# A change to a kernel

A Trainium2 kernel in raw Bass. Each change is traced through the code before it is run; then its result is given, and at the end why.

## The inputs

From the reference program:

~~~python
kernel_name = 'mk_flamingo_gated_d1_seqx_r4_6d3a7f'
~~~

The reference program's inputs, by name, type and shape:

~~~text
x: float32 [16, 128, 256]
ctx_1024: float32 [16, 128, 256]
g_xattn: float32 [1]
g_ffn: float32 [1]
L0_xattn_Wq: float32 [256, 256]
L0_xattn_Wk: float32 [256, 256]
L0_xattn_Wv: float32 [256, 256]
L0_xattn_Wo: float32 [256, 256]
L0_ffn_w1: float32 [1024, 256]
L0_ffn_conv_w: float32 [1024, 1, 3]
L0_ffn_conv_b: float32 [1024]
L0_ffn_w2: float32 [256, 1024]
~~~

## The kernel

This version passes the check below. Parts that the changes do not touch are left out, as marked.

~~~python
from contextlib import ExitStack
import concourse.bass as bass
from concourse import mybir
F32 = mybir.dt.float32
F32R = mybir.dt.float32r
BF16 = mybir.dt.bfloat16
F16 = mybir.dt.float16
ALU = mybir.AluOpType
ACT = mybir.ActivationFunctionType
AX = mybir.AxisListType
P = 128
NB = 16
D = 256
KD = D // P
NH = 16
DH = D // NH
HID = 1024
NC_ = HID // P
NG = 4
GH = NH // NG
ROW = P // NG
NP = 2
PG = NG // NP
SB = 4
GT = SB * P
NGRP = NB // SB
NT = NC_ * NGRP
HB = 4
EPS_LN = 1e-5
EPS_Q = 1e-5
QMAX = 127.0
WARM = 10
CB = 4
VB = 3
PIECES = 4
ROUND = 12582912.0
ROUND16 = 1536.0
TILES = {s: [2 * (s - SB - 2), 2 * (s - SB - 2) + 1] for s in range(SB + 2, NB)}
SUMS_STEP = SB + 3
FIRST_LATE = 20
LATE = {v: FIRST_LATE + 4 + v for v in range(8)}
LAST = NB - SB
FOLDED = (NGRP - 1) * NC_
OPENED = {v: [v + 4] for v in range(LAST - 4)}
OPENED.update({LAST - 3: [LAST, LAST + 1], LAST - 2: [LAST + 2], LAST - 1: [LAST + 3]})
ZQ = 4
def wait(eng, sem, value):
    if value > 0:
        eng.wait_ge(sem, value)
def seq(i):
    return 0 <= i < NB
def build(nc, x, ctxT, wqT, wkT, wvT, woT, w1T, w2T, cwb, gates, out):
    with ExitStack() as stack:
        def sb(name, shape, dt=F32):
            return stack.enter_context(nc.sbuf_tensor(name, shape, dt))
        def ps(name, cols):
            return stack.enter_context(nc.psum_tensor(name, [P, cols], F32))
        def sem(name):
            return stack.enter_context(nc.semaphore(name))
# ... lines 60 to 98 left out
        QT = [sb(f"QT{i}", [P, KD * P]) for i in range(2)]
        KT = [sb(f"KT{i}", [P, KD * 2 * P]) for i in range(3)]
        Qs = sb("Qs", [P, KD * 2 * P])
        V = [sb(f"V{i}", [P, NH * ROW]) for i in range(VB)]
        smax = sb("smax", [P, KD * P])
        prob = [sb(f"prob{i}", [P, PG * GH * P]) for i in range(NP)]
        U = sb("U", [P, GH * P])
# ... lines 106 to 135 left out
        ps_h = ps("ps_h", 512)
# ... lines 137 to 178 left out
        int_done, xq_ready, xq_done = sem("int_done"), sem("xq_ready"), sem("xq_done")
        total_done, mean1_done, squares_done, ones_done, ident16_done, sh1_done, sh2_done = sem("total_done"), sem("mean1_done"), sem("squares_done"), sem("ones_done"), sem("ident16_done"), sem("sh1_done"), sem("sh2_done")
        h_ready, raw_done, scaled_gp, scaled_dve, tap1_done, tap0_done, conv_done, z_done = (
            sem("h_ready"), sem("raw_done"), sem("scaled_gp"), sem("scaled_dve"), sem("tap1_done"), sem("tap0_done"),
            sem("conv_done"), sem("z_done"))
        zT_ready, zmax_step, zs_done, zdeq_done, zq_done, zqT_ready, zqT_done, f_ready, res_done = (
            sem("zT_ready"), sem("zmax_step"), sem("zs_done"), sem("zdeq_done"), sem("zq_done"),
            sem("zqT_ready"), sem("zqT_done"), sem("f_ready"), sem("res_done"))
        stored = sem("stored")
        block = stack.enter_context(nc.Block())
        def y_tile(T):
            G, c = divmod(T, NC_)
            return y[:, G * SB * HID:(G + 1) * SB * HID].rearrange("p (s c n) -> p c s n", s=SB, c=NC_)[:, c]
        def by_sequence(tile):
            return tile.rearrange("p (s n) -> p s n", n=P)
        def last_half(half, d):
            return half[:, :].rearrange("p (k n) -> p k n", n=GT)[:, :, (d - LAST) * P:(d - LAST + 1) * P]
        def late_bank(T):
            return ps_late[T % 2]
        def first_max(n, pair):
            return ps_score if n == 0 and pair == 0 else ps_max
        def on_gp(T):
            return T % 2 == 0 and T < FIRST_LATE
        def gp_tiles(T):
            return (min(T, FIRST_LATE) + 1) // 2
        def dve_tiles(T):
            return min(T, FOLDED) - gp_tiles(T)
        def loaded(i):
            return 16 * (i // CB + 1)
        @block.sync
        def _(sp):
            def load_x(i):
                sp.dma_start(xres[:, i * D:(i + 1) * D], x[i * P:(i + 1) * P, :]).then_inc(x_in[i], 16)
            def load_c(i):
                wait(sp, v_ready, i - CB + 1)
                sp.dma_start(cin[i % CB][:, :], ctxT[i * P:(i + 1) * P, :]).then_inc(c_in[i % CB], 16)
            tiled = "(k p) n -> p k n"
            def load_w(dst, src, k, done):
                sp.dma_start(dst[:, :].rearrange("p (k n) -> p k n", k=k), src.rearrange(tiled, p=P)).then_inc(done, 16)
            load_c(0)
            load_w(wk, wkT, KD, wk_in)
            load_x(0)
            load_w(wv, wvT, KD, wv_in)
            load_w(wq, wqT, KD, wq_in)
            load_x(1)
            load_c(1)
            sp.dma_start(gate_row[:, :], gates).then_inc(gate_in, 16)
            load_x(2)
            load_c(2)
            load_w(w1f, w1T, KD, w1_in)
            load_x(3)
            load_c(3)
            load_w(w2f, w2T, NC_, w2_in)
            load_w(wo, woT, KD, wo_in)
            sp.dma_start(conv[:, :], cwb).then_inc(small_in, 16)
            for i in range(4, NB):
                load_x(i)
                load_c(i)
            for v in range(NB):
                sp.wait_ge(res_done, v + 1)
                sp.dma_start(out[v * P:(v + 1) * P, :], xres[:, v * D:(v + 1) * D]).then_inc(stored, 16)
            sp.wait_ge(stored, 16 * NB)
        @block.gpsimd
        def _(gp):
            gp.memset(ident[:, :], 0.0).then_inc(ident_zero, 1)
            gp.memset(minus_half[:, :], -0.5).then_inc(const_done, 1)
            gp.memset(ones16[:, :], 1.0).then_inc(half_const, 1)
            gp.memset(shift16[:, :], -ROUND16 / P).then_inc(half_const, 1)
            gp.wait_ge(ident_zero, 1)
            gp.affine_select(out=ident[:, :], in_=ident[:, :], compare_op=ALU.not_equal, fill=1.0, base=0,
                             pattern=[[-1, P]], channel_multiplier=1).then_inc(ident_done, 1)
            gp.wait_ge(const_done, 1)
            def x_mean(i):
                gp.wait_ge(total_done, i - 1)
                gp.tensor_scalar(minus_mean[:, :], x_total[:, :], -1.0 / D, None, ALU.mult).then_inc(mean1_done, 1)
            def norm1(i):
                if i < 2:
                    gp.wait_ge(mv1_done, i + 1)
                    gp.tensor_scalar(var1[:, :], mv1[:, 1:2], EPS_LN, None, ALU.add).then_inc(var1_done, 1)
                else:
                    gp.wait_ge(squares_done, i - 1)
                    gp.tensor_scalar(var1[:, :], x_squares[:, :], 1.0 / D, EPS_LN, ALU.mult, ALU.add).then_inc(var1_done, 1)
                gp.wait_ge(var1_done, i + 1)
                wait(gp, xn_done, i)
                gp.tensor_tensor(rstd1[:, :], var1[:, :], minus_half[:, :], ALU.pow).then_inc(rstd1_done, 1)
                gp.wait_ge(rstd1_done, i + 1)
                if i < 2:
                    gp.tensor_scalar(shift1[:, :], mv1[:, 0:1], rstd1[:, :], -1.0, ALU.mult, ALU.mult).then_inc(sh1_done, 1)
                else:
                    gp.tensor_scalar(shift1[:, :], minus_mean[:, :], rstd1[:, :], 1.0, ALU.mult, ALU.mult).then_inc(sh1_done, 1)
                gp.wait_ge(sh1_done, i + 1)
                wait(gp, xT_ready, i - 1)
                gp.tensor_scalar(xn[i % 2][:, :], xres[:, i * D:(i + 1) * D], rstd1[:, :], shift1[:, :],
                                 ALU.mult, ALU.add).then_inc(xn_done, 1)
            def norm2(d):
                gp.wait_ge(mv2_done, d + 1)
                gp.tensor_scalar(var2[:, :], mv2[:, 1:2], EPS_LN, None, ALU.add).then_inc(var2_done, 1)
                gp.wait_ge(var2_done, d + 1)
                wait(gp, xn2_done, d)
                gp.tensor_tensor(rstd2[:, :], var2[:, :], minus_half[:, :], ALU.pow).then_inc(rstd2_done, 1)
                gp.wait_ge(rstd2_done, d + 1)
                gp.tensor_scalar(shift2[:, :], mv2[:, 0:1], rstd2[:, :], -1.0, ALU.mult, ALU.mult).then_inc(sh2_done, 1)
                gp.wait_ge(sh2_done, d + 1)
                gp.tensor_scalar(xn2[:, :], xres[:, d * D:(d + 1) * D], rstd2[:, :], shift2[:, :],
                                 ALU.mult, ALU.add).then_inc(xn2_done, 1)
            def round1(d):
                gp.wait_ge(qrec_done, d + 1)
                wait(gp, xq_ready, d)
                gp.tensor_scalar(xn2[:, :], xn2[:, :], qa[:, 2:3], ROUND, ALU.mult, ALU.add).then_inc(round_done, 1)
                gp.wait_ge(round_done, d + 1)
                if d >= LAST:
                    gp.tensor_scalar(qa[:, 3:4], qa[:, 1:2], w_mean[:, 0:1], None, ALU.mult).then_inc(scaled_step, 1)
                    gp.wait_ge(scaled_step, d - LAST + 1)
                    gp.tensor_scalar(xs[:, :], xn2[:, :], -ROUND, qa[:, 3:4], ALU.add, ALU.mult).then_inc(int_done, 1)
                    return
                gp.tensor_scalar(xq[:, :], xn2[:, :], -ROUND, 1.0, ALU.add, ALU.mult).then_inc(int_done, 1)
            def dequantise(T):
                G = T // NC_
                gp.wait_ge(raw_done, gp_tiles(T) + 1)
                gp.wait_ge(xq_done, 2 * SB * (G + 1))
                wait(gp, conv_done, T - HB + 1)
                gp.tensor_tensor(hid[T % HB][:, :], raw[:, :], deq[:, G * GT:(G + 1) * GT],
                                 ALU.mult).then_inc(scaled_gp, 1)
            def quantise2(v):
                gp.wait_ge(zs_done, v + 1)
                if 0 <= v - 3 <= len(LATE):
                    gp.wait_ge(conv_done, FIRST_LATE + v + 1)
                wait(gp, zqT_ready, v - ZQ + 1)
                gp.tensor_scalar(zq[v % ZQ][:, :], z[v], zmax[:, 4 * v + 2:4 * v + 3], ROUND16,
                                 ALU.mult, ALU.add).then_inc(zq_done, 1)
                gp.tensor_scalar(zdeq[:, v:v + 1], zmax[:, 4 * v + 1:4 * v + 2], w_deq[:, 0:1], None,
                                 ALU.mult).then_inc(zdeq_done, 1)
            norm1(0)
            norm1(1)
            x_mean(2)
            for s in range(NB):
                if seq(s - 2):
                    norm2(s - 2)
                    if s < NB - 1:
                        round1(s - 2)
                for T in TILES.get(s, ()):
                    if on_gp(T):
                        dequantise(T)
                if s == NB - 1:
                    round1(s - 2)
                if seq(s + 2):
                    norm1(s + 2)
                if seq(s + 3):
                    gp.wait_ge(sh1_done, s + 3)
                    x_mean(s + 3)
            gp.wait_ge(deq_done, 1)
            norm2(NB - 2)
            quantise2(0)
            round1(NB - 2)
            norm2(NB - 1)
            quantise2(1)
            round1(NB - 1)
            for v in range(2, NB):
                quantise2(v)
        @block.tensor
        def _(pe):
            def keep_busy(count, bank):
                for i in range(count):
                    pe.matmul(bank[:, 0:P], ident[:, :], ident[:, :], start=True, stop=True)
            def x_transpose(n):
                pe.wait_ge(xn_done, n + 1)
                wait(pe, x1_done, n - 2)
                for t in range(KD):
                    mm = pe.transpose(ps_xT[:, t * P:(t + 1) * P], xn[n % 2][:, t * P:(t + 1) * P], ident[:, :])
                mm.then_inc(xT_ready, 1)
            def project_k(n):
                pe.wait_ge(c_in[n % CB], loaded(n))
                if n == 1:
                    pe.wait_ge(k_done, 1)
                else:
                    wait(pe, v_done, n)
                for t in range(KD):
                    for k in range(KD):
                        mm = pe.matmul(ps_k[:, t * P:(t + 1) * P], wk[:, k * D + t * P:k * D + (t + 1) * P],
                                       cin[n % CB][:, k * P:(k + 1) * P], start=(k == 0), stop=(k == KD - 1))
                mm.then_inc(k_ready, 1)
            def project_v(n):
                pe.wait_ge(k_done, max(n + 1, 2))
                if n == 1:
                    pe.wait_ge(v_done, 1)
                for k in range(KD):
                    mm = pe.matmul(ps_v, cin[n % CB][:, k * P:(k + 1) * P], wv[:, k * D:(k + 1) * D],
                                   start=(k == 0), stop=(k == KD - 1))
                mm.then_inc(v_ready, 1)
            def project_q(n):
                pe.wait_ge(xT_done, n + 1)
                for t in range(KD):
                    for k in range(KD):
                        mm = pe.matmul(ps_q[:, t * P:(t + 1) * P], wq[:, k * D + t * P:k * D + (t + 1) * P],
                                       xnT[:, k * P:(k + 1) * P], start=(k == 0), stop=(k == KD - 1))
                mm.then_inc(q_ready, 1)
            def max_transpose(b):
                pe.wait_ge(max_done, NP * (b + 1))
                for t in range(KD):
                    mm = pe.transpose(ps_maxT[:, t * P:(t + 1) * P], smax[:, t * P:(t + 1) * P], ident[:, :])
                mm.then_inc(mT_ready, 1)
            def row_stage(b, pair):
                n = b + 1
                if n == 0:
                    pe.wait_ge(k_done, 1)
                if pair == 0:
                    if seq(b):
                        pe.wait_ge(shift_done, b + 1)
                    if seq(n):
                        pe.wait_ge(q_done, n + 1)
                else:
                    if seq(b):
                        pe.wait_ge(exp_done, NP * b + 1)
                    if 0 < n < NB:
                        pe.wait_ge(max_done, NP * n + 1)
                into = first_max(n, 1 - pair)
                for j in range(GH):
                    if seq(b):
                        for i in range(PG):
                            g = PG * pair + i
                            rows = slice(g * ROW, (g + 1) * ROW)
                            mm = pe.matmul(ps_score[:, i * 512 + j * P:i * 512 + (j + 1) * P],
                                           KT[b % 3][rows, j * P:(j + 1) * P], Qs[rows, j * P:(j + 1) * P],
                                           start=True, stop=True)
                            if j == GH - 1:
                                mm.then_inc(score_ready, 1)
                    if seq(n) and j % 2 == 0:
                        t = j // 2
                        for i in range(PG):
                            g = PG * (1 - pair) + i
                            rows = slice(g * ROW, (g + 1) * ROW)
                            mm = pe.matmul(into[:, i * 512 + t * 2 * P:i * 512 + (t + 1) * 2 * P],
                                           QT[n % 2][rows, t * P:(t + 1) * P],
                                           KT[n % 3][rows, t * 2 * P:(t + 1) * 2 * P], start=True, stop=True)
                            if t == KD - 1:
                                mm.then_inc(max_ready, 1)
            def weigh(a):
                pe.wait_ge(exp_done, NP * (a + 1))
                for j in range(GH):
                    for g in range(NG):
                        h = GH * g + j
                        mm = pe.matmul(ps_av[g * ROW:(g + 1) * ROW, j * P:(j + 1) * P],
                                       V[a % VB][:, h * ROW:(h + 1) * ROW],
                                       prob[g // PG][:, (g % PG * GH + j) * P:(g % PG * GH + j + 1) * P],
                                       start=True, stop=True)
                        if j == GH - 1:
                            mm.then_inc(av_ready, 1)
            def unweighted_transpose(a):
                pe.wait_ge(U_done, a + 1)
                for j in range(GH):
                    mm = pe.transpose(ps_uT[:, j * P:(j + 1) * P], U[:, j * P:(j + 1) * P], ident[:, :])
                mm.then_inc(uT_ready, 1)
            def att_transpose(a):
                pe.wait_ge(att_done, a + 1)
                for t in range(KD):
                    mm = pe.transpose(ps_aT[:, t * P:(t + 1) * P], att[:, t * P:(t + 1) * P], ident[:, :])
                mm.then_inc(aT_ready, 1)
            def project_out(a):
                pe.wait_ge(aT_done, a + 1)
                for t in range(KD):
                    mm = pe.matmul(ps_o, attT[:, t * P:(t + 1) * P], wo[:, t * D:(t + 1) * D],
                                   start=(t == 0), stop=(t == KD - 1))
                mm.then_inc(o_ready, 1)
            def int_transpose(d, tiles_before):
                pe.wait_ge(int_done, d + 1)
                if d >= LAST:
                    pe.wait_ge(v_done, NB)
                    wait(pe, xq_done, 2 * d if d > LAST else 0)
                    if d == NB - 1:
                        pe.wait_ge(zqT_done, 1)
                    for k in range(KD):
                        mm = pe.transpose(ps_xsT[:, k * P:(k + 1) * P], xs[:, k * P:(k + 1) * P], ident[:, :])
                    mm.then_inc(xq_ready, 1)
                    return
                if d == SUMS_STEP - 3:
                    pe.wait_ge(sum2_done, 1)
                wait(pe, scaled_dve, dve_tiles(tiles_before))
                for k in range(KD):
                    pe.transpose(ps_xqT[:, k * P:(k + 1) * P], xq[:, k * P:(k + 1) * P], ident16[:, :])
                pe.transpose(ps_deq, qa[:, 1:2].broadcast_to([P, P]), ident[:, :]).then_inc(xq_ready, 1)
            def w2_column_sums():
                pe.wait_ge(w2q_done, PIECES)
                pe.wait_ge(half_const, 2)
                pe.wait_ge(ident_h_done, 1)
                pe.wait_ge(xq_done, 2 * SB)
                pe.wait_ge(raw_done, gp_tiles(TILES[SUMS_STEP][0]))
                pe.wait_ge(scaled_dve, dve_tiles(TILES[SUMS_STEP][0]))
                for c in range(NC_):
                    mm = pe.matmul(ps_w2sum, ones16[:, :], w2q[:, c * D:(c + 1) * D],
                                   start=(c == 0), stop=(c == NC_ - 1))
                mm.then_inc(sum2_ready, 1)
            def hidden(T, ints_before):
                G, c = divmod(T, NC_)
                if T >= FOLDED:
                    pe.wait_ge(w1r_done, 2)
                    pe.wait_ge(xq_done, 2 * NB)
                    pe.wait_ge(scaled_dve, dve_tiles(T))
                    pe.wait_ge(x1_done, NB)
                    wait(pe, conv_done, T - 1)
                    for k in range(KD):
                        for half in (xsT_hi, xsT_lo):
                            mm = pe.matmul(late_bank(T)[:, :], w1r[:, k * HID + c * P:k * HID + (c + 1) * P],
                                           half[:, k * GT:(k + 1) * GT],
                                           start=(k == 0 and half is xsT_hi), stop=(k == KD - 1 and half is xsT_lo))
                    mm.then_inc(h_ready, 1)
                    return
                if T % 2:
                    wait(pe, raw_done if on_gp(T - 1) else scaled_dve,
                         gp_tiles(T) if on_gp(T - 1) else dve_tiles(T))
                else:
                    wait(pe, scaled_dve, dve_tiles(T))
                    pe.wait_ge(xq_done, 2 * min(ints_before, LAST))
                for k in range(KD):
                    mm = pe.matmul(ps_h[:, :], w1q[:, k * HID + c * P:k * HID + (c + 1) * P],
                                   xqT[:, k * LAST * P + G * GT:k * LAST * P + (G + 1) * GT],
                                   start=(k == 0), stop=(k == KD - 1))
                mm.then_inc(h_ready, 1)
            def step(s, between=lambda: None):
                b, n, a, d = s, s + 1, s - 1, s - 2
                tiles = TILES.get(s, ())
                if seq(d):
                    project_out(d)
                if seq(n):
                    project_v(n)
                if seq(a):
                    weigh(a)
                if seq(n):
                    x_transpose(n)
                max_transpose(b)
                if s == SUMS_STEP:
                    w2_column_sums()
                elif seq(d - 1):
                    int_transpose(d - 1, min(tiles, default=0))
                if seq(n):
                    project_q(n)
                if s == SUMS_STEP:
                    int_transpose(d - 1, min(tiles))
                if seq(a):
                    unweighted_transpose(a)
                between()
                for T in tiles[0:1]:
                    hidden(T, s - 2)
                row_stage(b, 0)
                for T in tiles[1:2]:
                    hidden(T, s - 2)
                if seq(a):
                    att_transpose(a)
                if seq(n + 1):
                    project_k(n + 1)
                else:
                    pe.wait_ge(v_done, NB)
                    keep_busy(4, ps_k)
                row_stage(b, 1)
            def last_step():
                b, a, d = NB - 1, NB - 2, NB - 3
                T, U_ = TILES[b]
                project_out(d)
                hidden(T, LAST)
                weigh(a)
                max_transpose(b)
                int_transpose(d - 1, T)
                unweighted_transpose(a)
                row_stage(b, 0)
                y_transpose(0)
                hidden(U_, LAST)
                att_transpose(a)
                row_stage(b, 1)
            def y_transpose(v):
                if v == 0:
                    pe.wait_ge(max_done, NP * NB)
                if v == 1:
                    pe.wait_ge(exp_done, NP * NB)
                pe.wait_ge(conv_done, NC_ * (v // SB + 1))
                wait(pe, z_done, v - 1)
                for c in range(NC_):
                    mm = pe.transpose(ps_z[v % 2][:, c * P:(c + 1) * P],
                                      y[:, v * HID + c * P:v * HID + (c + 1) * P], ident[:, :])
                mm.then_inc(zT_ready, 1)
            pe.wait_ge(ident_done, 1)
            keep_busy(WARM, ps_av)
            pe.wait_ge(wk_in, 16)
            project_k(0)
            x_transpose(0)
            keep_busy(3, ps_av)
            pe.wait_ge(wq_in, 16)
            project_q(0)
            project_k(1)
            row_stage(-1, 0)
            row_stage(-1, 1)
            x_transpose(1)
            keep_busy(2, ps_av)
            pe.wait_ge(wv_in, 16)
            project_v(0)
            project_q(1)
            max_transpose(0)
            pe.wait_ge(v_ones, VB)
            project_v(1)
            row_stage(0, 0)
            project_k(2)
            keep_busy(2, ps_av)
            row_stage(0, 1)
            pe.wait_ge(gate_in, 16)
            pe.wait_ge(ones_done, 1)
            pe.matmul(ps_setup[:, 0:2], ones[0:1, :], gate_row[:, :], start=True, stop=True).then_inc(gate_ready, 1)
            step(1)
            pe.wait_ge(wo_in, 16)
            def weight_mean(i):
                pe.wait_ge(gate_done, 1)
                pe.wait_ge(abs_done[i], 2)
                if i == 1:
                    pe.wait_ge(xq_done, 2 * 2)
                for half in range(2):
                    mm = pe.matmul(ps_setup[:, 2 + i:3 + i], ones[:, :], abs_sum[:, 2 * half + i:2 * half + i + 1],
                                   start=(half == 0), stop=(half == 1))
                mm.then_inc(sums_ready, 1)
            step(2, lambda: weight_mean(0))
            pe.wait_ge(mean_done, 1)
            pe.wait_ge(ident16_done, 1)
            step(3)
            step(4, lambda: weight_mean(1))
            pe.wait_ge(mean_done, 2)
            step(5)
            pe.wait_ge(w1q_done, PIECES)
            for s in range(SB + 2, NB - 1):
                step(s)
            last_step()
            def zq_transpose(v):
                pe.wait_ge(zq_done, v + 1)
                wait(pe, zqT_done, v)
                if v == 0:
                    pe.wait_ge(xq_done, 2 * (NB - 1))
                if v == 1:
                    pe.wait_ge(xq_done, 2 * NB)
                for c in range(NC_):
                    mm = pe.transpose(ps_zq.bitcast(F16)[:, c * P:(c + 1) * P],
                                      zq[v % ZQ][:, c * P:(c + 1) * P], ident_h[:, :])
                mm.then_inc(zqT_ready, 1)
            def project_down(v):
                if v == 0:
                    pe.wait_ge(att_done, NB)
                wait(pe, res_done, v)
                pe.wait_ge(zqT_done, v + 1)
                for c in range(NC_):
                    pe.matmul(ps_f, zqT[v % 2][:, c * P:(c + 1) * P], w2q[:, c * D:(c + 1) * D],
                              start=(c == 0), stop=False)
                pe.matmul(ps_f, shift16[:, :], w2sum[:, :], start=False, stop=True).then_inc(f_ready, 1)
# ... lines 625 to 658 left out
        def _(act):
            def sum_x(i):
                act.wait_ge(x_in[i], 16)
                wait(act, mean1_done, i - 2)
                act.activation(unused[0][:, :], xres[:, i * D:(i + 1) * D], ACT.Identity,
                               accum_out=x_total[:, :]).then_inc(total_done, 1)
            def square_x(i):
                act.wait_ge(mean1_done, i - 1)
                wait(act, var1_done, i)
                act.activation(unused[1][:, :], xres[:, i * D:(i + 1) * D], ACT.Square, bias=minus_mean[:, :],
                               accum_out=x_squares[:, :]).then_inc(squares_done, 1)
            def x_copy(n):
                act.wait_ge(xT_ready, n + 1)
                wait(act, q_ready, n)
                act.activation(xnT[:, :], ps_xT, ACT.Copy).then_inc(xT_done, 1)
            def k_copy(n):
                act.wait_ge(k_ready, n + 1)
                wait(act, score_ready, PG * NP * (n - 2))
                wait(act, max_ready, PG * NP * (n - 2))
                for e in range(2):
                    ac = act.activation(KT[n % 3][:, :].rearrange("p (t e k) -> p t e k", t=KD, e=2)[:, :, e, :],
                                        ps_k.rearrange("p (t k) -> p t k", t=KD), ACT.Identity,
                                        bias=shift_row[:, e:e + 1], scale=head_mask[:, e:e + 1])
                ac.then_inc(k_done, 1)
            def v_copy(n):
                act.wait_ge(v_ready, n + 1)
                wait(act, av_ready, NG * (n - VB + 1))
                act.activation(V[n % VB][:, :].rearrange("p (h w) -> p h w", w=ROW)[:, :, 0:DH],
                               ps_v.rearrange("p (h w) -> p h w", w=DH), ACT.Copy).then_inc(v_done, 1)
            def q_copy(n):
                act.wait_ge(q_ready, n + 1)
                wait(act, shift_done, n - 1)
                act.activation(QT[n % 2][:, :], ps_q, ACT.Copy).then_inc(q_done, 1)
            def exponent(b, pair):
                act.wait_ge(score_ready, PG * (NP * b + pair + 1))
                wait(act, av_ready, NG * b)
                act.activation(prob[pair][:, :], ps_score[:, :], ACT.Exp, scale=DH ** -0.5).then_inc(exp_done, 1)
            def u_copy(a):
                act.wait_ge(av_ready, NG * (a + 1))
                wait(act, uT_ready, a)
                act.activation(U[:, :], ps_av[:, :], ACT.Copy).then_inc(U_done, 1)
            def att_copy(a):
                act.wait_ge(aT_ready, a + 1)
                wait(act, o_ready, a)
                act.activation(attT[:, :], ps_aT, ACT.Copy).then_inc(aT_done, 1)
            def int_copy(d):
                act.wait_ge(xq_ready, d + 1)
                if d >= LAST:
                    act.activation(last_half(xsT_hi, d), ps_xsT.rearrange("p (k n) -> p k n", n=P),
                                   ACT.Copy).then_inc(hi_done, 1)
                    return
                act.activation(xqT[:, :].rearrange("p (k n) -> p k n", n=LAST * P)[:, :, d * P:(d + 1) * P],
                               ps_xqT.rearrange("p (k n) -> p k n", n=P), ACT.Copy).then_inc(xq_done, 1)
                act.activation(deq[:, d * P:(d + 1) * P], ps_deq, ACT.Identity,
                               scale=w_mean[:, 0:1]).then_inc(xq_done, 1)
            def raw_copy(T):
                act.wait_ge(h_ready, T + 1)
                wait(act, scaled_gp, gp_tiles(T))
                act.activation(raw[:, :], ps_h[:, :], ACT.Copy).then_inc(raw_done, 1)
            def middle_tap(T):
# ... lines 719 to 727 left out
                else:
                    act.wait_ge(scaled_dve, dve_tiles(T) + 1)
                act.activation(y_tile(T), by_sequence(hid[T % HB][:, :]), ACT.Identity,
                               bias=conv[:, 4 * c + 3:4 * c + 4],
                               scale=conv[:, 4 * c + 1:4 * c + 2]).then_inc(tap1_done, 1)
            def w2_sums_copy():
                act.wait_ge(sum2_ready, 1)
                act.activation(w2sum[:, :], ps_w2sum, ACT.Copy).then_inc(sum2_done, 1)
            def step(s, extra=lambda: None):
                b, n, a, d = s, s + 1, s - 1, s - 2
                tiles = TILES.get(s, ())
                last = TILES.get(s - 1, ())
                if seq(a):
                    exponent(a, 1)
# ... lines 742 to 767 left out
            def last_step():
                b, a, d = NB - 1, NB - 2, NB - 3
                before, now = TILES[b - 1], TILES[b]
                exponent(a, 1)
                middle_tap(before[0])
# ... lines 773 to 797 left out
            def weight_sum(i, k):
                w, loaded_w = ((w1f, w1_in), (w2f, w2_in))[i]
                def half():
                    act.wait_ge(loaded_w, 16)
                    act.activation(y[:, (2 * i + k) * HID:(2 * i + k + 1) * HID], w[:, k * HID:(k + 1) * HID], ACT.Abs,
                                   accum_out=abs_sum[:, 2 * k + i:2 * k + i + 1]).then_inc(abs_done[i], 1)
                return half
            def first_weights(k):
                def half():
                    act.wait_ge(w1q_done, PIECES)
                    act.activation(w1r[:, k * HID:(k + 1) * HID], w1q[:, k * HID:(k + 1) * HID],
                                   ACT.Copy).then_inc(w1r_done, 1)
                return half
# ... lines 811 to 818 left out
            act.wait_ge(small_in, 16)
            step(6, first_weights(1))
            for s in range(SB + 3, NB - 1):
                step(s)
            last_step()
            def silu(v):
                act.wait_ge(zT_ready, v + 1)
                act.activation(z[v], ps_z[v % 2][:, :], ACT.Silu).then_inc(z_done, 1)
            def quantised_copy(v):
                act.wait_ge(zqT_ready, v + 1)
                wait(act, f_ready, v - 1)
                act.activation(zqT[v % 2][:, :].bitcast(F32), ps_zq, ACT.Copy).then_inc(zqT_done, 1)
            act.activation(scratch[:, :], ones[:, 0:1], ACT.Silu)
            act.wait_ge(w2q_done, PIECES)
            u_copy(NB - 1)
            silu(0)
            middle_tap(19)
            int_copy(NB - 3)
            silu(1)
            middle_tap(20)
            att_copy(NB - 1)
            silu(2)
            middle_tap(21)
            int_copy(NB - 2)
            silu(3)
            middle_tap(22)
            quantised_copy(0)
            int_copy(NB - 1)
            middle_tap(23)
            for v in range(NB):
                if v + 1 < NB:
                    quantised_copy(v + 1)
                if v in LATE:
                    middle_tap(LATE[v])
                for u in OPENED.get(v, ()):
                    silu(u)
        @block.vector
        def _(dve):
            def at(i):
                return xres[:, i * D:(i + 1) * D]
            def norm_stats1(i):
                dve.wait_ge(x_in[i], 16)
                wait(dve, mv1_done, i)
                dve.bn_stats(stats1[:, :], at(i)).then_inc(st1_done, 1)
                dve.wait_ge(st1_done, i + 1)
                wait(dve, xn_done, i)
                dve.bn_aggr(mv1[:, :], stats1[:, :]).then_inc(mv1_done, 1)
            def row_max(n, pair):
                dve.wait_ge(max_ready, PG * (NP * n + 2 - pair))
                dst = smax[:, :].rearrange("p (t g e d) -> p g t e d", t=KD, g=NG, e=2)[:, pair * PG:(pair + 1) * PG, :, :, 0]
                dve.tensor_reduce(dst, first_max(n, pair)[:, :].rearrange("p (g t e k) -> p g t e k", g=PG, t=KD, e=2),
                                  AX.X, ALU.max).then_inc(max_done, 1)
            def shift_q(b):
                dve.wait_ge(mT_ready, b + 1)
                dve.wait_ge(q_done, b + 1)
                for e in range(2):
                    tt = dve.scalar_tensor_tensor(
                        Qs[:, :].rearrange("p (t e q) -> p t e q", t=KD, e=2)[:, :, e, :],
                        ps_maxT.rearrange("p (t q) -> p t q", t=KD), max_row[:, e:e + 1],
                        QT[b % 2][:, :].rearrange("p (t q) -> p t q", t=KD), ALU.mult, ALU.add)
                tt.then_inc(shift_done, 1)
            def normalise(a):
                av = ps_uT[:, :].rearrange("p (h w) -> p h w", w=ROW)
                dve.wait_ge(uT_ready, a + 1)
                dve.reciprocal(rden[:, :].unsqueeze(2), av[:, :, DH:DH + 1]).then_inc(rden_done, 1)
                dve.wait_ge(rden_done, a + 1)
                dve.tensor_tensor(att[:, :].rearrange("p (h w) -> p h w", w=DH), av[:, :, 0:DH],
                                  rden[:, :].unsqueeze(2).broadcast_to([P, NH, DH]), ALU.mult).then_inc(att_done, 1)
            def residual1(a):
                dve.wait_ge(o_ready, a + 1)
                dve.scalar_tensor_tensor(at(a), ps_o, gate[:, 0:1], at(a), ALU.mult, ALU.add).then_inc(x1_done, 1)
                dve.wait_ge(x1_done, a + 1)
                wait(dve, mv2_done, a)
                dve.bn_stats(stats2[:, :], at(a)).then_inc(st2_done, 1)
                dve.wait_ge(st2_done, a + 1)
                wait(dve, xn2_done, a)
                dve.bn_aggr(mv2[:, :], stats2[:, :]).then_inc(mv2_done, 1)
            def quantise1(d):
                dve.wait_ge(xn2_done, d + 1)
                dve.tensor_reduce(qa[:, 0:1], xn2[:, :], AX.X, ALU.max,
                                  apply_absolute_value=True).then_inc(amax_done, 1)
                dve.wait_ge(amax_done, d + 1)
                wait(dve, xq_ready, d)
                dve.tensor_scalar(qa[:, 1:2], qa[:, 0:1], EPS_Q, 1.0 / QMAX, ALU.max, ALU.mult).then_inc(qstep_done, 1)
                dve.wait_ge(qstep_done, d + 1)
                dve.reciprocal(qa[:, 2:3], qa[:, 1:2]).then_inc(qrec_done, 1)
            def dequantise(T):
                G = T // NC_
                dve.wait_ge(h_ready, T + 1)
                dve.wait_ge(xq_done, 2 * SB * (G + 1))
                wait(dve, conv_done, T - HB + 1)
                dve.tensor_tensor(hid[T % HB][:, :], ps_h[:, :], deq[:, G * GT:(G + 1) * GT],
                                  ALU.mult).then_inc(scaled_dve, 1)
            def outer_taps(T):
                c = T % NC_
                h3, y3 = by_sequence(late_bank(T)[:, :] if T >= FOLDED else hid[T % HB][:, :]), y_tile(T)
                dve.wait_ge(tap1_done, T + 1)
                dve.scalar_tensor_tensor(y3[:, :, 1:P], h3[:, :, 0:P - 1], conv[:, 4 * c:4 * c + 1], y3[:, :, 1:P],
                                         ALU.mult, ALU.add).then_inc(tap0_done, 1)
                dve.wait_ge(tap0_done, T + 1)
                dve.scalar_tensor_tensor(y3[:, :, 0:P - 1], h3[:, :, 1:P], conv[:, 4 * c + 2:4 * c + 3],
                                         y3[:, :, 0:P - 1], ALU.mult, ALU.add).then_inc(conv_done, 1)
            def ternary(k, wf, wt, i, step_done, done):
                n = KD * HID // PIECES
                wf, wt = wf[:, k * n:(k + 1) * n], wt[:, k * n:(k + 1) * n]
                dve.wait_ge(scale_done, i + 1)
                dve.tensor_scalar(wf, wf, w_scale[:, i:i + 1], 1.0, ALU.mult, ALU.min).then_inc(step_done, 1)
                dve.wait_ge(step_done, 2 * k + 1)
                dve.tensor_scalar(wf, wf, -1.0, ROUND, ALU.max, ALU.add).then_inc(step_done, 1)
                dve.wait_ge(step_done, 2 * k + 2)
                dve.tensor_scalar(wt, wf, ROUND, None, ALU.subtract).then_inc(done, 1)
            def remainder(d):
                dve.wait_ge(hi_done, d - LAST + 1)
                dve.tensor_tensor(last_half(xsT_lo, d), ps_xsT.rearrange("p (k n) -> p k n", n=P),
                                  last_half(xsT_hi, d), ALU.subtract).then_inc(xq_done, 2)
            def step(s, extra=lambda k: None):
                b, n, a, d = s, s + 1, s - 1, s - 2
                tiles, last = TILES.get(s, ()), TILES.get(s - 1, ())
                if seq(b):
                    row_max(b, 0)
                if seq(d):
                    residual1(d)
                for T in last[0:1]:
                    outer_taps(T)
                extra(0)
                shift_q(b)
                for T in last[1:2]:
                    outer_taps(T)
                if seq(a):
                    normalise(a)
                if seq(d):
                    quantise1(d)
                if seq(n):
                    row_max(n, 1)
                for T in tiles[1:2]:
                    dequantise(T)
                extra(1)
            def last_step():
                b, a, d = NB - 1, NB - 2, NB - 3
                before, now = TILES[b - 1], TILES[b]
                row_max(b, 0)
                residual1(d)
                outer_taps(before[0])
                shift_q(b)
                outer_taps(before[1])
                normalise(a)
                quantise1(d)
                dequantise(now[1])
                remainder(d - 1)
                outer_taps(now[0])
            dve.wait_ge(ident_done, 1)
            halves = ident[:, :].rearrange("p (g e d) -> p e g d", e=2, d=DH)
            for e in range(2):
                dve.tensor_reduce(head_mask[:, e:e + 1], halves[:, 1 - e], AX.XY, ALU.add)
                dve.tensor_reduce(shift_row[:, e:e + 1], halves[:, e, :, 0], AX.X, ALU.add, negate=True)
                first = dve.tensor_reduce(max_row[:, e:e + 1], halves[:, e, :, 0], AX.X, ALU.add)
            first.then_inc(mask_done, 1)
            for i in range(VB):
                dve.memset(V[i][:, :].rearrange("p (h w) -> p h w", w=ROW)[:, :, DH + 1:ROW], 0.0)
                dve.memset(V[i][:, :].rearrange("p (h w) -> p h w", w=ROW)[:, :, DH:DH + 1], 1.0).then_inc(v_ones, 1)
            norm_stats1(0)
            dve.memset(smax[:, :], 0.0).then_inc(max_zero, 1)
            dve.memset(ones[:, :], 1.0).then_inc(ones_done, 1)
            norm_stats1(1)
            dve.tensor_copy(ident16[:, :], ident[:, :]).then_inc(ident16_done, 1)
            dve.tensor_copy(ident_h[:, :], ident[:, :]).then_inc(ident_h_done, 1)
            dve.wait_ge(max_zero, 1)
            row_max(0, 1)
            step(0)
            step(1)
            dve.wait_ge(gate_done, 1)
            def weight_scale(i):
                dve.wait_ge(sums_ready, i + 1)
                dve.tensor_scalar(w_mean[:, i:i + 1], ps_setup[:, 2 + i:3 + i], 1.0 / (HID * D), EPS_Q,
                                  ALU.mult, ALU.max).then_inc(mean_done, 1)
                dve.wait_ge(mean_done, i + 1)
                dve.reciprocal(w_scale[:, i:i + 1], w_mean[:, i:i + 1]).then_inc(scale_done, 1)
                if i == 1:
                    dve.tensor_scalar(w_deq[:, 0:1], w_mean[:, 1:2], gate[:, 1:2], None, ALU.mult).then_inc(deq_done, 1)
            def pieces(first, *weight, scale=None):
                def part(k):
                    ternary(first + k, *weight)
                    if scale is not None and k == 1:
                        weight_scale(scale)
                return part
            step(2, lambda k: weight_scale(0) if k == 1 else None)
            step(3, pieces(0, w1f, w1q, 0, wq1_step, w1q_done))
            step(4, pieces(2, w1f, w1q, 0, wq1_step, w1q_done, scale=1))
            step(5, pieces(0, w2f, w2q, 1, wq2_step, w2q_done))
            dve.wait_ge(small_in, 16)
            step(6, pieces(2, w2f, w2q, 1, wq2_step, w2q_done))
            for s in range(SB + 3, NB - 1):
                step(s)
            last_step()
            def token_scale(v):
                m = zmax[:, 4 * v:4 * v + 4]
                dve.wait_ge(z_done, v + 1)
                dve.tensor_reduce(m[:, 0:1], z[v], AX.X, ALU.max,
                                  apply_absolute_value=True).then_inc(zmax_step, 1)
                dve.wait_ge(zmax_step, 2 * v + 1)
                dve.tensor_scalar(m[:, 1:2], m[:, 0:1], EPS_Q, 1.0 / QMAX, ALU.max, ALU.mult).then_inc(zmax_step, 1)
                dve.wait_ge(zmax_step, 2 * v + 2)
                dve.reciprocal(m[:, 2:3], m[:, 1:2]).then_inc(zs_done, 1)
            def residual2(v):
                dve.wait_ge(f_ready, v + 1)
                dve.wait_ge(zdeq_done, v + 1)
                dve.scalar_tensor_tensor(at(v), ps_f, zdeq[:, v:v + 1], at(v),
                                         ALU.mult, ALU.add).then_inc(res_done, 1)
            residual1(NB - 2)
            dequantise(20)
            token_scale(0)
            normalise(NB - 1)
            outer_taps(19)
            quantise1(NB - 2)
            dequantise(21)
            remainder(NB - 3)
            residual1(NB - 1)
            outer_taps(20)
            token_scale(1)
            dequantise(22)
            quantise1(NB - 1)
            remainder(NB - 2)
            outer_taps(21)
            token_scale(2)
            dequantise(23)
            outer_taps(22)
            remainder(NB - 1)
            for v in range(NB):
                if v + 3 < LAST:
                    token_scale(v + 3)
                if LAST <= v + 2 < NB:
                    token_scale(v + 2)
                residual2(v)
                if v <= len(LATE):
                    outer_taps(FIRST_LATE + 3 + v)
def kernel(x, ctx_1024, g_xattn, g_ffn, L0_xattn_Wq, L0_xattn_Wk, L0_xattn_Wv, L0_xattn_Wo,
           L0_ffn_w1, L0_ffn_conv_w, L0_ffn_conv_b, L0_ffn_w2):
    import numpy as np
    import concourse.bacc as bacc
    from concourse.bass_utils import run_bass_kernel_spmd
    ctx = np.asarray(ctx_1024).reshape(NB, P, KD, P).transpose(0, 3, 2, 1)
    taps = np.asarray(L0_ffn_conv_w).reshape(NC_, P, 3).transpose(1, 0, 2)
    bias = np.asarray(L0_ffn_conv_b).reshape(NC_, P, 1).transpose(1, 0, 2)
    def heads(w, *order):
        return np.asarray(w).reshape(KD, NG, 2, DH, D)[:, :, ::-1].transpose(*order, 3, 4).reshape(D, D)
    arrays = {
        "x": np.asarray(x).reshape(NB * P, D),
        "ctxT": ctx.reshape(NB * P, KD * P),
        "wqT": np.asarray(L0_xattn_Wq).T,
        "wkT": np.asarray(L0_xattn_Wk).T,
        "wvT": heads(L0_xattn_Wv, 1, 0, 2).T,
        "woT": heads(np.asarray(L0_xattn_Wo).T, 0, 2, 1),
        "w1T": np.asarray(L0_ffn_w1).T,
        "w2T": np.asarray(L0_ffn_w2).T,
        "cwb": np.concatenate([taps, bias], axis=2).reshape(P, 4 * NC_),
        "gates": np.concatenate([np.asarray(g_xattn), np.asarray(g_ffn)]).reshape(1, 2),
    }
    arrays = {k: np.ascontiguousarray(v) for k, v in arrays.items()}
    nc = bacc.Bacc("TRN2", target_bir_lowering=False, num_devices=1)
    aps = [nc.dram_tensor(k, v.shape, F32, kind="ExternalInput").ap() for k, v in arrays.items()]
    out = nc.dram_tensor("out", (NB * P, D), F32, kind="ExternalOutput").ap()
    build(nc, *aps, out)
    r = run_bass_kernel_spmd(nc, [arrays], core_ids=[0])
    return r.results[0]["out"].reshape(NB, P, D)
~~~

## The check

Each version is built for the chip and then run in the instruction-level simulator with its race detector on. The run must end, and the outputs must be finite and agree with the reference within bounds. A version can fail by a data race, a semaphore race, a deadlock, NaN or inf, wrong values, a read of memory that it has not written, or a refusal by the build. The simulator fills memory that was never written with NaN and refuses most reads of bytes that still belong to an earlier tile. The race detector takes semaphore waits and drains, with what follows from them, as order. Queue order serves between TensorE's matmuls and transposes, except in the row-tile case below; on another engine it does not order a compute instruction's write after an earlier compute instruction's read, whatever the distance. It also counts as data races, when nothing orders them, two engines on one PSUM bank and 32-partition quadrant, reads included; two matmuls from different row tiles of one tiling mode into one bank and quadrant; and two Pool instructions in which different Q7 cores both read or both write the same 16 partitions, the cores being counted from each operand's start partition. A wait on an engine's compute instruction covers its earlier compute instructions. Most reads of SBUF or PSUM bytes last written under another tensor's name are refused, padding included.

## Change 1, to the kernel above

~~~diff
--- before.py
+++ after.py
@@ -314,12 +314,10 @@
             for s in range(NB):
                 if seq(s - 2):
                     norm2(s - 2)
-                    if s < NB - 1:
-                        round1(s - 2)
                 for T in TILES.get(s, ()):
                     if on_gp(T):
                         dequantise(T)
-                if s == NB - 1:
+                if seq(s - 2):
                     round1(s - 2)
                 if seq(s + 2):
                     norm1(s + 2)
@@ -486,8 +484,9 @@
                     wait(pe, raw_done if on_gp(T - 1) else scaled_dve,
                          gp_tiles(T) if on_gp(T - 1) else dve_tiles(T))
                 else:
-                    wait(pe, scaled_dve, dve_tiles(T))
                     pe.wait_ge(xq_done, 2 * min(ints_before, LAST))
+                    if T >= FIRST_LATE:
+                        pe.wait_ge(scaled_dve, dve_tiles(T))
                 for k in range(KD):
                     mm = pe.matmul(ps_h[:, :], w1q[:, k * HID + c * P:k * HID + (c + 1) * P],
                                    xqT[:, k * LAST * P + G * GT:k * LAST * P + (G + 1) * GT],
@@ -946,10 +945,10 @@
                     outer_taps(T)
                 if seq(a):
                     normalise(a)
+                if seq(n):
+                    row_max(n, 1)
                 if seq(d):
                     quantise1(d)
-                if seq(n):
-                    row_max(n, 1)
                 for T in tiles[1:2]:
                     dequantise(T)
                 extra(1)
~~~

### Trace

1. The diff, hunk by hunk.
 - Hunk 1 (Pool): `round1(s - 2)` now follows `dequantise(T)` in every step, as step 15 already had it. It touches xn2, xq, xs, qa, raw, hid and int_done.
 - Hunk 2 (TensorE, even-T `hidden`, T < FOLDED): `wait(pe, scaled_dve, dve_tiles(T))` goes for T < 20 and stays for T = 20, 22. It guards bank `ps_h`.
 - Hunk 3 (VectorE `step`): `row_max(n, 1)` moves ahead of `quantise1(d)`. It touches smax, qa and max_done.

2. Hunk 1: can Pool's `dequantise(T)` need the round of the same step? At s=6, T=0: it waits `raw_done >= 1` and `xq_done >= 8`. The latter needs int copies 0..3, and `round1(3)` ran in Pool step 5. At s=10, T=8 needs `xq_done >= 16`, copies 0..7, with `round1(7)` in step 9. TensorE step s calls `int_transpose(s - 3)`, also one Pool step earlier. No printed wait closes a cycle. ACT's step is partly left out, but it can use int_done of round s-2 only through `int_transpose(s - 2)`, which belongs to step s+1.

3. Hunk 1, memory. `round1(d)` overwrites xn2 after `qrec_done >= d+1`, which follows VectorE's reduce through amax_done and qstep_done. Writing xq waits `xq_ready >= d` beforehand. At s=14 no norm1 follows; does the next `norm2(13)` overwrite xn2 under an open read? It waits its own `var2_done`, `rstd2_done` and `sh2_done`, which cover earlier Pool instructions. Closed.

4. Hunk 3: `row_max(n, 1)` needs `max_ready >= 2*(2n+1)` from TensorE `row_stage(b, 0)`. That needs shift_done b+1, issued earlier in this VectorE step, and q_done n+1, resting on `norm1(s+1)` in Pool step s-1. That norm follows `round1(s-3)`, fed by `quantise1(s-3)` in VectorE step s-1. `hidden(T)` before the row stage needs xq_done 2(s-2), again older rounds. No circle appears. Writing smax follows `shift_q(b)`, whose mT_ready wait puts the transposes' reads first. Closed.

5. Hunk 2: who reads `ps_h` before an even tile? `dequantise(T-1)` on VectorE, in step s-1, as its last work before extra(1). The removed wait for T=2 was scaled_dve >= 1; for T=18, dve_tiles(18) = 18-9 = 9, exactly `dequantise(17)`.

6. Does another wait replace it? `step` calls `int_transpose(d - 1, min(tiles, default=0))` before `hidden`, and its d < LAST path has `wait(pe, scaled_dve, dve_tiles(tiles_before))`. At s=7 the call has tiles_before=2, wait 1, and `w2_column_sums` waits likewise. At s=10, T=8 waits 4. At s=14, `int_transpose(11, 16)` waits 8, covering tile 15. These are closed for T=2..16; T=0 has no earlier VectorE tile.

7. T=18 lies in TensorE `last_step`: `project_out(d)`, then `hidden(T, LAST)`, and only afterwards `int_transpose(d - 1, T)`. That call has d=12, so it takes the `d >= LAST` branch, which has no scaled_dve wait. What precedes `hidden(18)`?
 - `xq_done >= 24`: the int copies through 11, from ACT.
 - `aT_done >= 14`: the copy of att 13, resting on `att_done >= 14` from `normalise(13)`, before `dequantise(17)` on VectorE.
 - `max_done >= 31` in `row_stage(14, 1)`: `row_max(15, 1)`, also before `dequantise(17)`.
 - `exp_done >= 29` and `v_done >= 16`: from ACT.

8. Could ACT carry the order? Only `middle_tap(17)` waits scaled_dve 9 in the printed scheme. ACT `last_step` opens with `exponent(a, 1)` and `middle_tap(before[0])`, which is tile 16, so tile 17's tap comes later. ACT's `last_step`, `middle_tap` and `step` are partly left out; no printed line has the att 13 copy wait for tile 17.

9. So `hidden(18)` with start=True can write `ps_h[:, :]` while VectorE's `dequantise(17)` reads all 512 columns of it. The Trainium skill's PSUM page says two engines on one bank and quadrant at once are an unarbitrated collision. TensorE queue order says nothing about VectorE. `hidden(17)` is earlier on the same queue, but its h_ready only starts the read.

10. Even T=20 and T=22 keep the wait, and odd tiles keep theirs (`hidden(19)` waits raw_done 10). The gap is T=18 alone. Hunks 1 and 3 show no fault. The forecast is a data race on `ps_h` between tile 17's VectorE read and tile 18's matmul, reported by the detector; the left-out ACT lines are the one reservation.

Verdict before the run: it fails with a data race (chance of passing: 10 in 100).

### Result

The version failed with a data race.

~~~text
PsumBankConflict: PSUM bank conflict (core 0): DVE READ(ps_h) and the earlier PE WRITE(ps_h) both use PSUM bank 7, partitions 0-31, and nothing orders them: the earlier instruction is PE instruction #1033 and engine DVE is only synchronized with PE instructions through #1012.
Prior Instruction I-2009 :  PE Matmult wait:S[xq_done]>=24 out=[dt.float32@ps_h_set:[[512, 128], [1, 512]]] in=[dt.bfloat16@xqT_set+1024:[[3072, 128], [1, 512]], dt.bfloat16@w1q_set+256:[[2048, 128], [1, 128]]] start_tensor_calc=True stop_tensor_calc=False tile_size=(128, 128) tile_position=(0, 0) 
Current Instruction I-3998 : DVE TensorTensor wait:S[conv_done]>=14 out=[dt.float32@hid1_set:[[512, 128], [1, 512]]] in=[dt.float32@ps_h_set:[[512, 128], [1, 512]], dt.float32@deq_set+1024:[[1536, 128], [1, 512]]] op=AluOpType.mult  update:S[scaled_dve]++1
~~~

## Trying a fix

Steps 7 to 9 found this fault: VectorE's TensorTensor is `dequantise(17)`, reading `ps_h` into hid1, and the PE write in bank 7, waiting only `xq_done` >= 24, is `hidden(18)`. The repair restores scaled_dve >= 9 there; other even tiles below 20 stay covered.

~~~diff
--- before.py
+++ after.py
@@ -486,5 +486,5 @@
                 else:
                     pe.wait_ge(xq_done, 2 * min(ints_before, LAST))
-                    if T >= FIRST_LATE:
+                    if T >= TILES[NB - 1][0]:
                         pe.wait_ge(scaled_dve, dve_tiles(T))
                 for k in range(KD):
~~~

TILES[15][0] is 18, so `hidden(18)` waits scaled_dve >= 9, the increment of `dequantise(17)`. That tile depends on `hidden(17)`, conv_done and earlier copies, all issued before, and the original kernel had the same wait, so no circle should form. Tiles 2 to 16 rest on the waits in `int_transpose` and `w2_column_sums`. The remaining risk is a second fault in the two reorderings, hidden behind this one or resting on left-out ACT lines. Chance of passing: 91 in 100.

The patched version passed the check.

The run confirms that wait 9 before `hidden(18)` suffices for the check; the patched version was not run on a chip. The patch cures the fault. It gives up only tile 18's part of hunk 2: the wait stays away for tiles 0 to 16, and hunks 1 and 3 are kept, though no run tested either alone. Tiles 20 and 22 keep their waits, and no other printed place needs mending.

## Why change 1 failed

The rule that decides the case is that accesses by two engines to one PSUM bank and quadrant must be ordered. It stands in the check and in the Trainium skill's PSUM page, by which the hardware does not arbitrate: overlap raises `PSUM_COLLISION` and readers mostly get wrong data. Before the change, `wait(pe, scaled_dve, dve_tiles(T))` protected tile 17's values from the start=True matmul. A run of the failing version on a chip is exposed to this; it was not run.

The trace in hindsight. Step 7 decided it, by setting `last_step`'s order against the `d >= LAST` branch; step 9 named the very pair of the message. Its numbers hold when recounted. Step 8 rested partly on left-out ACT lines; the message settles that doubt, since nothing orders the pair. Steps 2 to 4 also lacked ACT's full step; the patched version keeps hunks 1 and 3 of the change and passes, which settles them together for the check.

To carry over. When a wait is dropped because an earlier call on the same queue already makes it, check every caller, including a separately written last step, for call order and for branches that return before that wait.
